# A change to a kernel

A Trainium2 kernel in raw Bass. Each change is traced through the code before it is run; then its result is given, and at the end why.

## The inputs

From the reference program:

~~~python
kernel_name = 'mk_conv_seq_d2_conv_nchw512_2d7994'
~~~

The reference program's inputs, by name, type and shape:

~~~text
x: float32 [8, 512, 32, 32]
L0_conv_gn_w: float32 [512]
L0_conv_gn_b: float32 [512]
L0_conv_qkv_w: float32 [1536, 512]
L0_conv_out_w: float32 [512, 512]
L0_conv_out_b: float32 [512]
L1_conv_gn_scale: float32 [512]
L1_conv_gn_bias: float32 [512]
L1_conv_wq: float32 [512, 512]
L1_conv_bq: float32 [512]
L1_conv_wk: float32 [512, 512]
L1_conv_bk: float32 [512]
L1_conv_wv: float32 [512, 512]
L1_conv_bv: float32 [512]
L1_conv_wp: float32 [512, 512]
L1_conv_bp: float32 [512]
~~~

## The kernel

This version passes the check below. Parts that the changes do not touch are left out, as marked.

~~~python
from contextlib import ExitStack
import concourse.bass as bass
from concourse import mybir
ALU = mybir.AluOpType
ACT = mybir.ActivationFunctionType
F32 = mybir.dt.float32
F32R = mybir.dt.float32r
AX_X = mybir.AxisListType.X
P = 128
B, C, N = 8, 512, 1024
KT = C // P
JT = N // P
HEADS, HD = 8, 64
PAIRS = HEADS // 2
QU = 256
TILES = QU // P
UNITS = N // QU
HALF = 512
TURNS = JT // 2
PROBS = 4
SCALE = float(C) ** -0.5
EPS0, EPS1 = 1e-5, 1e-6
GROUPS = 32
V_GNW, V_GNB, V_OB, V_GS, V_GB, V_BQ, V_BK, V_BV, V_BP = range(9)
W_QK, W_V, W_O, W_Q1, W_K1, W_P1, W_V1 = 0, 8, 12, 16, 20, 24, 28
CHUNKS = W_Q1
def f(ap):
    return ap.bitcast(F32)
def wait(eng, sem, value):
    if isinstance(value, int) and value <= 0:
        return
    eng.wait_ge(sem, value)
def wait_apart(eng, sem, value, passed):
    eng.wait_ge(sem, value)
    eng.sem_inc(passed, 1)
class Slots:
    def __init__(self, pre, items, act_kinds, dve_kinds, whole=None):
        self.pre, self.items = pre, items
        self.act_kinds, self.dve_kinds = act_kinds, dve_kinds
        self.pos = {it: n for n, it in enumerate(items)}
        self.act = self.running(items, act_kinds)
        self.dve = self.running(items, dve_kinds)
        self.pre_act = self.running(pre, act_kinds)
        self.pre_dve = self.running(pre, dve_kinds)
        w = whole or self
        self.per_full, self.per_act, self.per_dve = len(w.items), w.act[-1], w.dve[-1]
    @staticmethod
    def running(items, kinds):
        counts = [0]
        for it in items:
            counts.append(counts[-1] + (it[0] in kinds))
        return counts
    def slot(self, it):
        return self.pos[it] % 2
    def full(self, b, it):
        return b * self.per_full + (len(self.pre) + self.pos[it] + 1)
    def act_done(self, b, it):
        return b * self.per_act + (self.pre_act[-1] + self.act[self.pos[it] + 1])
    def dve_done(self, b, it):
        return b * self.per_dve + (self.pre_dve[-1] + self.dve[self.pos[it] + 1])
    def act_before(self, b):
        return b * self.per_act + self.pre_act[-1]
    def dve_before(self, b):
        return b * self.per_dve + self.pre_dve[-1]
    def wait_free(self, eng, act_released, dve_released, b, it):
# ... lines 66 to 75 left out
        if kind in self.act_kinds:
            wait(eng, act_released, b * self.per_act + act)
        if kind in self.dve_kinds:
            wait(eng, dve_released, b * self.per_dve + dve)
def over_batches(eng, body):
    body(0, False)
    with eng.Fori(1, B - 1, 1) as b:
        body(b, False)
    body(B - 1, True)
def split_weights(nc, x, w_in, v_in, t_in, scratch, w_m_dram, vecs, tables, b2, norm, n_hi, n_lo):
    with ExitStack() as ctx:
        def sb(name, shape, dt=F32):
            return ctx.enter_context(nc.sbuf_tensor(name, shape, dt))
        def sem(name):
            return ctx.enter_context(nc.semaphore(name))
# ... lines 91 to 96 left out
        both = sb("w_split", [P, 2, 4, 2, HALF], F32R)
        prod = ctx.enter_context(nc.psum_tensor("w_prod", [P, KT, HALF], F32))
        bias = ctx.enter_context(nc.psum_tensor("w_bias", [P, HALF], F32))
        group = ctx.enter_context(nc.psum_tensor("first_group", [P, 2, HALF], F32))
# ... lines 101 to 111 left out
            def load(g):
                sp.dma_start(raw[:, g % 2], w_in[:, 4 * g:4 * g + 4, :]).then_inc(loaded[g % 2], 16)
            def store(g):
                sp.wait_ge(lo_done, g + 1)
                sp.dma_start(scratch[:, 4 * g:4 * g + 4], f(both[:, g % 2])).then_inc(stored[g % 2], 16)
# ... lines 117 to 134 left out
        def _(act):
            def hi(g):
                act.wait_ge(loaded[g % 2], 16 * (g // 2 + 1))
                if g >= 2:
                    act.wait_ge(stored[g % 2], 16 * (g // 2))
                nc.scalar.activation(both[:, g % 2, :, 0, :], raw[:, g % 2], ACT.Copy).then_inc(hi_done, 1)
            hi(0)
            hi(1)
# ... lines 143 to 146 left out
            act.wait_ge(prod_done, 1)
            nc.scalar.activation(w_m[:], prod[:, :, :], ACT.Copy).then_inc(prod_copied, 1)
        @block.vector
        def _(dve):
            def lo(g):
                dve.wait_ge(hi_done, g + 1)
                nc.vector.tensor_tensor(both[:, g % 2, :, 1, :], raw[:, g % 2], f(both[:, g % 2, :, 0, :]),
                                        ALU.subtract).then_inc(lo_done, 1)
# ... lines 155 to 168 left out
            dve.wait_ge(bias_done, 1)
            nc.vector.tensor_tensor(b2[:], bias[:, 0:KT], vecs[:, V_BP, :], ALU.add).then_inc(b2_done, 1)
            dve.wait_ge(b2_done, 1)
        @block.tensor
# ... lines 173 to 187 left out
        @block.gpsimd
        def _(pool):
            pool.wait_ge(small_in, 32)
            norm.power(pool, group_read, 2)
            for ct in range(KT):
                norm.tile_lo(pool, 0, ct, first_x[:, ct], n_hi[:, ct], n_lo[:, ct])
class Norm:
    CHAIN = 6
# ... lines 196 to 216 left out
    def half_stats(self, ct, k, x):
        self.nc.vector.bn_stats(self.stats[:, ct, k, :], x[:, k * HALF:(k + 1) * HALF]).then_inc(self.halves, 1)
    def join_halves(self, dve, n, ct):
        v = self.nc.vector
        wait_apart(dve, self.halves, n * (2 * KT) + (2 * ct + 2), self.passed)
        v.bn_aggr(self.mv[:, ct, :], self.stats[:, ct].rearrange("p a b -> p (a b)")).then_inc(self.tiles, 1)
    def tile_stats(self, dve, n, ct, x):
        for k in range(2):
            self.half_stats(ct, k, x)
        self.join_halves(dve, n, ct)
    def mean_matmul(self, pe, n, out):
        pe.wait_ge(self.tiles, n * KT + KT)
        return self.nc.tensor.matmul(out, self.averager, self.mv[:, :, 0], start=True, stop=True)
    def after_means(self, dve, n, psum, released, released_count):
        v = self.nc.vector
        v.tensor_copy(self.gmean[:], psum).then_inc(released, 1)
        dve.wait_ge(released, released_count)
        dve.wait_ge(self.tiles, n * KT + KT)
        v.tensor_tensor(self.dev[:], self.mv[:, :, 0], self.gmean[:], ALU.subtract).then_inc(self.chain, 1)
        dve.wait_ge(self.chain, n * self.CHAIN + 1)
        v.tensor_tensor(self.var[:], self.dev[:], self.dev[:], ALU.mult).then_inc(self.chain, 1)
        dve.wait_ge(self.chain, n * self.CHAIN + 2)
        v.tensor_tensor(self.var[:], self.var[:], self.mv[:, :, 1], ALU.add).then_inc(self.chain, 1)
    def var_matmul(self, pe, n, out):
        pe.wait_ge(self.chain, n * self.CHAIN + 3)
        return self.nc.tensor.matmul(out, self.averager, self.var[:], start=True, stop=True)
    def after_vars(self, second, psum, released):
        self.nc.vector.tensor_scalar(self.vareps[:], psum, self.affine[second][2], None, ALU.add).then_inc(released, 1)
    def power(self, pool, released, released_count):
        pool.wait_ge(released, released_count)
        self.nc.gpsimd.tensor_tensor(self.rstd[:], self.vareps[:], self.minus_half, ALU.pow
                                     ).then_inc(self.rstd_ready, 1)
    def coefficients(self, dve, n, second):
        v = self.nc.vector
        weight, shift, _ = self.affine[second]
        dve.wait_ge(self.rstd_ready, n + 1)
        v.tensor_tensor(self.a[:], self.rstd[:], weight, ALU.mult).then_inc(self.chain, 1)
        dve.wait_ge(self.chain, n * self.CHAIN + 4)
        v.tensor_tensor(self.ma[:], self.gmean[:], self.a[:], ALU.mult).then_inc(self.chain, 1)
        dve.wait_ge(self.chain, n * self.CHAIN + 5)
        v.tensor_tensor(self.b[:], shift, self.ma[:], ALU.subtract).then_inc(self.chain, 1)
    def tile_hi(self, act, n, ct, x, out):
        act.wait_ge(self.chain, n * self.CHAIN + 6)
        self.nc.scalar.activation(out, x, ACT.Identity, bias=self.b[:, ct:ct + 1],
                                  scale=self.a[:, ct:ct + 1]).then_inc(self.hi_done, 1)
    def tile_mid(self, dve, n, ct, x):
        dve.wait_ge(self.chain, n * self.CHAIN + 6)
        dve.wait_ge(self.hi_done, n * KT + (ct + 1))
        self.nc.vector.tensor_scalar(x, x, self.a[:, ct:ct + 1], self.b[:, ct:ct + 1], ALU.mult, ALU.add
                                     ).then_inc(self.mid_done, 1)
    def tile_lo(self, pool, n, ct, x, hi, out):
        pool.wait_ge(self.mid_done, n * KT + (ct + 1))
        self.nc.gpsimd.tensor_tensor(out, x, f(hi), ALU.subtract).then_inc(self.lo_done, 1)
def three(nc, out, w_hi, w_lo, m_hi, m_lo, first, last):
    nc.tensor.matmul(out, w_hi, m_hi, start=first, stop=False)
    nc.tensor.matmul(out, w_hi, m_lo, start=False, stop=False)
    return nc.tensor.matmul(out, w_lo, m_hi, start=False, stop=last)
def attend_heads(nc, x, x1, scratch, vecs, ident, norm, n_hi, n_lo):
    with ExitStack() as ctx:
        def sb(name, shape, dt=F32):
            return ctx.enter_context(nc.sbuf_tensor(name, shape, dt))
        def sem(name):
            return ctx.enter_context(nc.semaphore(name))
        U = HEADS * UNITS
        TILES_KEPT = 6
        LAG = 2
        BEHIND = 3
        w_qk = sb("w_qk", [P, 2, 2, KT, P], F32R)
        w_vo = sb("w_vo", [P, 4, 2, HALF], F32R)
        vt = sb("vt", [P, JT, HEADS, P], F32R)
        q_st = sb("q_st", [P, 2, N], F32R)
        k_hi = sb("k_hi", [P, 2, N], F32R)
        k_lo = sb("k_lo", [P, 2, N], F32R)
        probs = sb("probs", [P, TILES_KEPT, N])
        pt_hi = sb("pt_hi", [P, TURNS, 2, QU], F32R)
        pt_lo = sb("pt_lo", [P, TURNS, 2, QU], F32R)
        side = sb("side", [P, 2, QU])
        o_mid = sb("o_mid", [P, 2, N])
        o_hi = sb("o_hi", [P, PAIRS, N], F32R)
        o_lo = sb("o_lo", [P, PAIRS, N], F32R)
        x_in = sb("x_in", [P, 2, N])
        neg_max = sb("neg_max", [P, TILES_KEPT])
        total = sb("total", [P, TILES_KEPT])
        inverse = sb("inverse", [P, TILES_KEPT])
        slot = ctx.enter_context(nc.psum_tensor("slot", [P, 2, 2 * HALF], F32))
        turn = ctx.enter_context(nc.psum_tensor("turn", [P, 2, 2, QU], F32))
        mix = ctx.enter_context(nc.psum_tensor("mix", [P, 2, HALF], F32))
        x_loaded = [sem("x_loaded0"), sem("x_loaded1")]
        qk_loaded = [sem("wqk_loaded0"), sem("wqk_loaded1")]
        v_loaded = [sem(f"wv_loaded{i}") for i in range(4)]
        o_loaded = [sem(f"wo_loaded{i}") for i in range(4)]
        r_loaded = [sem(f"residual_loaded{i}") for i in range(KT)]
        y_stored = [sem(f"y_stored{i}") for i in range(KT)]
        scale_passed = sem("scale_passed")
        zeroed = sem("zeroed")
        slot_full = sem("slot_full")
        act_released = sem("act_released")
        dve_released = sem("dve_released")
        q_hi_ready = sem("q_hi_ready")
        k_hi_twice = sem("k_hi_twice")
        max_ready = sem("max_ready")
        inverse_ready = sem("inverse_ready")
        probs_ready = sem("probs_ready")
        turn_full = sem("turn_full")
        turn_hi = sem("turn_hi")
        turn_lo = sem("turn_lo")
        mixed = sem("mixed")
        side_ready = sem("side_ready")
        mix_added = sem("mix_added")
        pair_hi = sem("pair_hi")
        pair_lo = sem("pair_lo")
        STATS_AT, MEANS_AT, VARS_AT, COEF_AT, NORM_AT = 4, 22, 24, 25, 27
        def projected_at(s):
            if s >= U:
                return HEADS, s - U
            if s % 2 == 0 and s // UNITS + 1 < HEADS:
                return s // UNITS + 1, (s % UNITS) // 2
            return None
        def order(last):
            items = []
            for s in range(U):
                items.append(("S", s, 0))
                if projected_at(s):
# ... lines 340 to 351 left out
        def x_count(b, k):
            return b * (8 * 2 * KT) + 16 * (k // 2 + 1)
        def x1_tile(m):
            return (4, 5, 2, 3)[m]
        block = ctx.enter_context(nc.Block())
        @block.sync
        def _(sp):
            def load_x(b, last, i):
                if last:
                    sp.wait_ge(y_stored[i], 16)
                source = x1[0] if last else x[b + 1]
                sp.dma_start(x_in[:, i % 2], source[i * P:(i + 1) * P, :]).then_inc(x_loaded[i % 2], 16)
            def load_qk(h):
                sp.dma_start(f(w_qk[:, h % 2].rearrange("p a k m -> p (a k m)")),
                             scratch[:, W_QK + h % HEADS].rearrange("p a n -> p (a n)")).then_inc(qk_loaded[h % 2], 16)
            def load_vo(c, chunk, loaded):
                sp.dma_start(f(w_vo[:, c]), scratch[:, chunk + c]).then_inc(loaded[c], 16)
            def k_hi_again(r, b, h, half):
                cols = slice(half * HALF, (half + 1) * HALF)
                sp.wait_ge(act_released, r.act_done(b, ("QK", h, half)) if h else 1 + half)
                sp.dma_start(f(k_hi[0:HD, h % 2, cols]), f(k_hi[HD:P, h % 2, cols])).then_inc(k_hi_twice, 16)
            for c in range(2):
                load_qk(c)
# ... lines 375 to 380 left out
                def store(m):
                    sp.wait_ge(dve_released, r.dve_done(b, ("OUT", m)))
                    sp.dma_start(x1[b, m * P:(m + 1) * P, :], probs[:, x1_tile(m), :]).then_inc(y_stored[m], 16)
# ... lines 384 to 432 left out
        def _(pe):
# ... lines 434 to 451 left out
            def body(b, last):
                r = ring_last if last else ring
                def project_v(i):
                    r.wait_free(pe, act_released, dve_released, b, ("V", i))
                    for kt in range(KT):
                        if i == 0:
                            pe.wait_ge(v_loaded[kt], b * 16 + 16)
                        for jj in range(2):
                            js = slice((2 * i + jj) * P, (2 * i + jj + 1) * P)
                            mm = three(nc, slot[:, r.slot(("V", i)), jj * HALF:(jj + 1) * HALF],
                                       n_hi[:, kt, js], n_lo[:, kt, js],
                                       w_vo[:, kt, 0, :], w_vo[:, kt, 1, :], kt == 0, kt == KT - 1)
                    mm.then_inc(slot_full, 1)
                def scores(u, t):
# ... lines 466 to 476 left out
                    for half in range(2):
                        cols = slice(half * HALF, (half + 1) * HALF)
                        out = slot[:, r.slot(("S", u, t)), cols]
                        nc.tensor.matmul(out, q_st[:, h % 2, at:at + P], k_hi[:, h % 2, cols], start=True, stop=False)
                        mm = nc.tensor.matmul(out, q_st[:, h % 2, at:at + P], k_lo[:, h % 2, cols],
                                              start=False, stop=True)
                    mm.then_inc(slot_full, 1)
                def turn_item(u, a):
                    if a == 0:
                        pe.wait_ge(probs_ready, b * (TILES * U) + TILES * (u + 1))
                    wait(pe, turn_lo, b * (TURNS * U) + (TURNS * u + a - 1))
                    for jj in range(2):
                        for t in range(TILES):
                            mm = nc.tensor.transpose(turn[:, a % 2, jj, t * P:(t + 1) * P],
                                                     probs[:, (TILES * u + t) % TILES_KEPT,
                                                           (2 * a + jj) * P:(2 * a + jj + 1) * P], ident)
                    mm.then_inc(turn_full, 1)
                def mix_item(k):
                    u, a = k // TURNS, k % TURNS
                    pe.wait_ge(turn_lo, b * (TURNS * U) + (k + 1))
                    if k == 0:
                        pe.wait_ge(dve_released, r.dve_done(b, ("V", JT // 2 - 1)))
                    if a == 0:
                        wait(pe, mix_added, b * U + (u - 1))
                    for n, part in enumerate((pt_hi, pt_lo)):
                        for jj in range(2):
                            mm = nc.tensor.matmul(mix[:, u % 2, 0:QU], vt[:, 2 * a + jj, u // UNITS, :], part[:, a, jj, :],
                                                  start=(n == 0 and a + jj == 0),
                                                  stop=(n == 1 and a == TURNS - 1 and jj == 1))
                    mm.then_inc(mixed, 1)
                def project_out(m, pairs):
                    if 0 in pairs:
                        r.wait_free(pe, act_released, dve_released, b, ("OUT", m))
                        pe.wait_ge(o_loaded[m], b * 16 + 16)
                    w = w_vo[:, m].rearrange("p a (k m) -> p a k m", k=KT)
                    for kt in pairs:
                        if m == 0:
                            pe.wait_ge(pair_lo, b * PAIRS + (kt + 1))
                        for half in range(2):
                            cols = slice(half * HALF, (half + 1) * HALF)
                            mm = three(nc, slot[:, r.slot(("OUT", m)), cols], w[:, 0, kt], w[:, 1, kt],
                                       o_hi[:, kt, cols], o_lo[:, kt, cols], kt == 0, kt == PAIRS - 1)
                    if PAIRS - 1 in pairs:
                        mm.then_inc(slot_full, 1)
                def group_stats(s, product):
                    r.wait_free(pe, act_released, dve_released, b, ("GN", s))
                    product(pe, b + 1, slot[:, r.slot(("GN", s)), 0:KT]).then_inc(slot_full, 1)
# ... lines 524 to 555 left out
        def _(act):
            def qk_hi(r, b, h, half):
                at = r.slot(("QK", h, half)) if h else half
                act.wait_ge(slot_full, r.full(b, ("QK", h, half)) if h else 1 + half)
                cols = slice(half * HALF, (half + 1) * HALF)
                nc.scalar.activation(q_st[0:HD, h % 2, cols], slot[0:HD, at, 0:HALF], ACT.Copy, scale=SCALE
                                     ).then_inc(q_hi_ready, 1)
                nc.scalar.activation(k_hi[HD:P, h % 2, cols], slot[HD:P, at, 0:HALF], ACT.Copy).then_inc(act_released, 1)
            for half in range(2):
                qk_hi(ring, 0, 0, half)
            def body(b, last):
                r = ring_last if last else ring
                def v_hi(i):
                    act.wait_ge(slot_full, r.full(b, ("V", i)))
                    for jj in range(2):
                        src = slot[:, r.slot(("V", i)), jj * HALF:(jj + 1) * HALF].rearrange("p (g e d) -> p g e d", g=PAIRS, e=2)
                        dst = vt[:, 2 * i + jj].rearrange("p (g e) (w d) -> p g (e w) d", e=2, w=2)[:, :, 0:4:3]
                        done = nc.scalar.activation(dst, src, ACT.Copy)
                    done.then_inc(act_released, 1)
                def exponentials(u, t):
                    i = TILES * u + t
                    act.wait_ge(max_ready, b * (TILES * U) + (i + 1))
                    wait(act, turn_full, b * (TURNS * U) + TURNS * (u - 2))
                    k = i % TILES_KEPT
                    for m in range(KT):
                        if i == x1_tile(m):
                            wait(act, y_stored[m], b * 16)
                    nc.scalar.activation(probs[:, k, :], slot[:, r.slot(("S", u, t)), :], ACT.Exp,
                                         bias=neg_max[:, k:k + 1], accum_out=total[:, k:k + 1]).then_inc(act_released, 1)
                def turn_his(u, a):
                    act.wait_ge(turn_full, b * (TURNS * U) + (TURNS * u + a + 1))
                    wait(act, mixed, b * (TURNS * U) + (TURNS * (u - 1) + a + 1))
                    nc.scalar.activation(pt_hi[:, a], turn[:, a % 2], ACT.Copy).then_inc(turn_hi, 1)
                def sides(u):
                    odd = (u // UNITS) % 2
                    to, frm = (slice(HD, P), slice(0, HD)) if odd else (slice(0, HD), slice(HD, P))
                    act.wait_ge(mixed, b * (TURNS * U) + TURNS * (u + 1))
                    wait(act, mix_added, b * U + (u - 1))
                    nc.scalar.activation(side[to, u % 2, :], mix[frm, u % 2, 0:QU], ACT.Copy).then_inc(side_ready, 1)
                def pair_his(u):
                    g = u // (2 * UNITS)
                    act.wait_ge(mix_added, b * U + (u + 1))
                    nc.scalar.activation(o_hi[:, g, :], o_mid[:, g % 2], ACT.Copy).then_inc(pair_hi, 1)
                for s in range(U + LAG + 2):
                    turned = LAG <= s < U + LAG
                    part = projected_at(s) if s < U + (0 if last else LAG) else None
                    if turned:
                        turn_his(s - LAG, 0)
                    if LAG < s <= U:
                        exponentials(s - 1, 1)
                    if turned:
                        turn_his(s - LAG, 1)
                    if s < U and part:
                        exponentials(s, 0)
                    if turned:
                        turn_his(s - LAG, 2)
                    if 0 <= s - LAG - 1 < U:
# ... lines 613 to 633 left out
        def _(dve):
            nc.vector.memset(f(k_lo[HD:P, :, :]), 0.0).then_inc(zeroed, 1)
            def qk_lo(r, b, h, half):
                at = r.slot(("QK", h, half)) if h else half
                dve.wait_ge(q_hi_ready, b * (2 * HEADS) + (2 * h + half + 1))
                s = slot[:, at, 0:HALF]
                cols = slice(half * HALF, (half + 1) * HALF)
                nc.vector.scalar_tensor_tensor(q_st[HD:P, h % 2, cols], s[0:HD], SCALE, f(q_st[0:HD, h % 2, cols]),
                                               ALU.mult, ALU.subtract)
                dve.wait_ge(act_released, r.act_done(b, ("QK", h, half)) if h else 1 + half)
                nc.vector.tensor_tensor(k_lo[0:HD, h % 2, cols], s[HD:P], f(k_hi[HD:P, h % 2, cols]), ALU.subtract
                                        ).then_inc(dve_released, 1)
            for half in range(2):
                qk_lo(ring, 0, 0, half)
            def body(b, last):
                r = ring_last if last else ring
                def v_lo(i):
                    dve.wait_ge(act_released, r.act_done(b, ("V", i)))
                    for jj in range(2):
                        src = slot[:, r.slot(("V", i)), jj * HALF:(jj + 1) * HALF].rearrange("p (g e d) -> p g e d", g=PAIRS, e=2)
                        heads = vt[:, 2 * i + jj].rearrange("p (g e) (w d) -> p g (e w) d", e=2, w=2)
                        done = nc.vector.tensor_tensor(heads[:, :, 1:3], src, f(heads[:, :, 0:4:3]), ALU.subtract)
                    done.then_inc(dve_released, 1)
                def maxima(u, t):
                    k = (TILES * u + t) % TILES_KEPT
                    dve.wait_ge(slot_full, r.full(b, ("S", u, t)))
                    nc.vector.tensor_reduce(neg_max[:, k:k + 1], slot[:, r.slot(("S", u, t)), :], AX_X, ALU.max,
                                            negate=True).then_inc(max_ready, 1)
                def inverses(u, t):
                    k = (TILES * u + t) % TILES_KEPT
                    dve.wait_ge(act_released, r.act_done(b, ("S", u, t)))
                    nc.vector.reciprocal(inverse[:, k:k + 1], total[:, k:k + 1]).then_inc(inverse_ready, 1)
                def turn_los(u, a):
                    dve.wait_ge(turn_hi, b * (TURNS * U) + (TURNS * u + a + 1))
                    nc.vector.tensor_tensor(pt_lo[:, a], turn[:, a % 2], f(pt_hi[:, a]), ALU.subtract).then_inc(turn_lo, 1)
                def add_sides(u):
                    own = slice(HD, P) if (u // UNITS) % 2 else slice(0, HD)
                    at = (u % UNITS) * QU
                    dve.wait_ge(side_ready, b * U + (u + 1))
                    g = u // (2 * UNITS)
                    if u % (2 * UNITS) == 0:
                        wait(dve, pair_lo, b * PAIRS + (g - 1))
                    nc.vector.tensor_tensor(o_mid[own, g % 2, at:at + QU], mix[own, u % 2, 0:QU], side[own, u % 2, :], ALU.add
                                            ).then_inc(mix_added, 1)
                def residual(m):
                    dve.wait_ge(slot_full, r.full(b, ("OUT", m)))
                    dve.wait_ge(r_loaded[m], b * 16 + 16)
                    y = probs[:, x1_tile(m), :]
                    nc.vector.scalar_tensor_tensor(y, slot[:, r.slot(("OUT", m)), :], vecs[:, V_OB, m:m + 1], y,
                                                   ALU.add, ALU.add).then_inc(dve_released, 1)
                for s in range(U + LAG + 2):
                    turned = LAG <= s < U + LAG
                    part = projected_at(s) if s < U + (0 if last else LAG) else None
                    if turned:
                        turn_los(s - LAG, 0)
                    if LAG < s <= U:
                        inverses(s - 1, 1)
                    if s < U:
                        maxima(s, 0)
                    if turned:
                        turn_los(s - LAG, 1)
                        if s < U and part:
                            inverses(s, 0)
                        turn_los(s - LAG, 2)
                    if 0 <= s - LAG - 1 < U:
                        add_sides(s - LAG - 1)
                    if s < U and not (part and turned):
                        inverses(s, 0)
                    if LAG <= s < U and not part:
                        maxima(s, 1)
                    if turned and s >= U:
                        turn_los(s - LAG, 3)
                    if part:
                        qk_lo(r, b, *part)
                    if turned and s < U:
                        turn_los(s - LAG, 3)
                    if LAG <= s < U and part:
                        maxima(s, 1)
                    if s < LAG:
                        maxima(s, 1)
                        inverses(s, 1)
# ... lines 715 to 731 left out
                        norm.coefficients(dve, b + 1, int(last))
                    if NORM_AT <= s < NORM_AT + KT:
                        norm.tile_mid(dve, b + 1, s - NORM_AT, x_in[:, (s - NORM_AT) % 2])
                for m in range(KT):
                    residual(m)
            over_batches(dve, body)
        @block.gpsimd
        def _(pool):
            def body(b, last):
                r = ring_last if last else ring
                def normalise(u, t):
                    k = (TILES * u + t) % TILES_KEPT
                    wait_apart(pool, inverse_ready, b * (TILES * U) + (TILES * u + t + 1), scale_passed)
                    nc.gpsimd.tensor_scalar(probs[:, k, :], probs[:, k, :], inverse[:, k:k + 1], 1.0,
                                            ALU.mult, ALU.mult).then_inc(probs_ready, 1)
                def pair_los(u):
                    g = u // (2 * UNITS)
                    pool.wait_ge(pair_hi, b * PAIRS + (g + 1))
                    nc.gpsimd.tensor_tensor(o_lo[:, g, :], o_mid[:, g % 2], f(o_hi[:, g, :]), ALU.subtract
                                            ).then_inc(pair_lo, 1)
                for s in range(U + LAG + 2):
                    if LAG < s <= U:
                        normalise(s - 1, 1)
                    if s < U:
                        normalise(s, 0)
                    if s < LAG:
                        normalise(s, 1)
                    if s >= LAG + 2 and (s - LAG - 2) % (2 * UNITS) == 2 * UNITS - 1:
                        pair_los(s - LAG - 2)
                    if s == VARS_AT:
                        norm.power(pool, dve_released, r.dve_done(b, ("GN", s)))
                    if NORM_AT <= s < NORM_AT + KT:
                        ct = s - NORM_AT
                        norm.tile_lo(pool, b + 1, ct, x_in[:, ct % 2], n_hi[:, ct], n_lo[:, ct])
            over_batches(pool, body)
def attend_single(nc, x1, out, w_in, w_m_dram, vecs, b2, ident, norm, n_hi, n_lo):
    with ExitStack() as ctx:
        def sb(name, shape, dt=F32):
            return ctx.enter_context(nc.sbuf_tensor(name, shape, dt))
        def sem(name):
            return ctx.enter_context(nc.semaphore(name))
        w_q = sb("w_q", [P, KT, 2, HALF], F32R)
        w_k = sb("w_k", [P, KT, 2, HALF], F32R)
        w_m = sb("w_m", [P, KT, 2, HALF], F32R)
# ... lines 776 to 778 left out
        v_lo = sb("v1_lo", [P, JT, C], F32R)
        q_hi = sb("q1_hi", [P, KT, QU], F32R)
        q_lo = sb("q1_lo", [P, KT, QU], F32R)
        probs = sb("probs1", [P, PROBS, N])
        pt_hi = sb("pt1_hi", [P, JT, QU], F32R)
        pt_lo = sb("pt1_lo", [P, JT, QU], F32R)
        x_in = sb("x1_in", [P, 2, N])
# ... lines 786 to 790 left out
        slot = ctx.enter_context(nc.psum_tensor("slot1", [P, 2, 2 * HALF], F32))
        turn = ctx.enter_context(nc.psum_tensor("turn1", [P, 2, 2, QU], F32))
        mix = ctx.enter_context(nc.psum_tensor("mix1", [P, 2, HALF], F32))
# ... lines 794 to 806 left out
        probs_ready = sem("probs1_ready")
# ... lines 808 to 811 left out
        mix_added = sem("mix1_added")
        U = UNITS
        MEANS_AT, VARS_AT = 1, 2
        def order(last):
            items = [("Q", 0), ("V", 0), ("V", 1)]
            for s in range(U):
                items += [("S", s, 0), ("S", s, 1)]
                if s + 1 < U:
                    items.append(("Q", s + 1))
                if s == 0:
                    items += [("V", 2), ("V", 3)]
                if not last and s in (MEANS_AT, VARS_AT):
                    items.append(("GN", s))
            return items if last else items + [("K", m) for m in range(KT)]
# ... lines 826 to 828 left out
        def x_count(b, k):
            return b * (8 * 2 * KT) + 16 * (k // 2 + 1)
        chunks = [(w, kt) for w in (w_k, w_q, w_m) for kt in range(KT)]
        STAGED = PROBS * N // HALF
        def staged(i):
            i %= STAGED
            return probs[:, i // 2, (i % 2) * HALF:(i % 2 + 1) * HALF]
        block = ctx.enter_context(nc.Block())
        @block.sync
        def _(sp):
            def load_x(b, i):
                sp.dma_start(x_in[:, i % 2], x1[b, i * P:(i + 1) * P, :]).then_inc(x_loaded[i % 2], 16)
# ... lines 841 to 845 left out
            def body(b, last):
                def residual(u):
                    wait(sp, y_stored[u % 2], b * 32 + 16 * (u // 2))
                    sp.dma_start(y[:, u % 2], x1[b, :, u * QU:(u + 1) * QU].rearrange("(k p) n -> p k n", p=P)
                                 ).then_inc(y_loaded[u % 2], 16)
                def store(u):
                    sp.wait_ge(mix_added, b * (KT * U) + KT * (u + 1))
                    sp.dma_start(out[b, :, u * QU:(u + 1) * QU].rearrange("(k p) n -> p k n", p=P), y[:, u % 2]
                                 ).then_inc(y_stored[u % 2], 16)
# ... lines 855 to 881 left out
        def _(pe):
# ... lines 883 to 903 left out
            def body(b, last):
                r = ring_last if last else ring
                def project_v(i):
                    r.wait_free(pe, act_released, dve_released, b, ("V", i))
                    for jj in range(2):
                        js = slice((2 * i + jj) * P, (2 * i + jj + 1) * P)
                        for kt in range(KT):
                            mm = three(nc, slot[:, r.slot(("V", i)), jj * HALF:(jj + 1) * HALF],
                                       n_hi[:, kt, js], n_lo[:, kt, js], w_m[:, kt, 0, :], w_m[:, kt, 1, :],
                                       kt == 0, kt == KT - 1)
                    mm.then_inc(slot_full, 1)
                def project_q(u):
                    r.wait_free(pe, act_released, dve_released, b, ("Q", u))
                    cols = slice(u * QU, (u + 1) * QU)
                    for m in range(KT):
                        for kt in range(KT):
                            ms = slice(m * P, (m + 1) * P)
                            mm = three(nc, slot[:, r.slot(("Q", u)), m * QU:(m + 1) * QU],
                                       w_q[:, kt, 0, ms], w_q[:, kt, 1, ms],
                                       n_hi[:, kt, cols], n_lo[:, kt, cols], kt == 0, kt == KT - 1)
                    mm.then_inc(slot_full, 1)
# ... lines 925 to 937 left out
                def turn_item(u, a):
                    if a == 0:
                        pe.wait_ge(probs_ready, b * (TILES * U) + TILES * (u + 1))
                    wait(pe, turn_lo, b * (TURNS * U) + (TURNS * u + a - 1))
                    for jj in range(2):
                        for t in range(TILES):
                            mm = nc.tensor.transpose(turn[:, a % 2, jj, t * P:(t + 1) * P],
                                                     probs[:, (TILES * u + t) % PROBS,
                                                           (2 * a + jj) * P:(2 * a + jj + 1) * P], ident)
                    mm.then_inc(turn_full, 1)
                def mixes(u):
                    pe.wait_ge(turn_lo, b * (TURNS * U) + TURNS * (u + 1))
                    if u == 0:
                        pe.wait_ge(dve_released, r.dve_done(b, ("V", 3)))
                    for ot in range(KT):
                        wait(pe, mix_added, b * (KT * U) + (KT * u + ot - 1))
                        os = slice(ot * P, (ot + 1) * P)
                        for j in range(JT):
                            mm = three(nc, mix[:, ot % 2, 0:QU], v_hi[:, j, os], v_lo[:, j, os], pt_hi[:, j, :], pt_lo[:, j, :],
                                       j == 0, j == JT - 1)
                        mm.then_inc(mix_full, 1)
                def group_stats(s, product):
                    r.wait_free(pe, act_released, dve_released, b, ("GN", s))
                    product(pe, b + (B + 1), slot[:, r.slot(("GN", s)), 0:KT]).then_inc(slot_full, 1)
# ... lines 962 to 991 left out
        def _(act):
            def split_hi(i):
                w, kt = chunks[i]
                act.wait_ge(w_loaded[i], 16)
                nc.scalar.activation(w[:, kt, 0, :], staged(i), ACT.Copy).then_inc(w_hi, 1)
            def k_his(r, b, m, n):
                at = m % 2 if n is b else r.slot(("K", m))
                act.wait_ge(slot_full, m + 1 if n is b else r.full(b, ("K", m)))
                nc.scalar.activation(k_hi[:, m], slot[:, at, :], ACT.Identity,
                                     bias=vecs[:, V_BK, m:m + 1]).then_inc(act_released, 1)
# ... lines 1002 to 1006 left out
            def body(b, last):
                r = ring_last if last else ring
                def v_his(i):
                    act.wait_ge(slot_full, r.full(b, ("V", i)))
                    nc.scalar.activation(v_hi[:, 2 * i:2 * i + 2].rearrange("p j c -> p (j c)"),
                                         slot[:, r.slot(("V", i)), :], ACT.Copy).then_inc(act_released, 1)
                def q_his(u):
                    act.wait_ge(slot_full, r.full(b, ("Q", u)))
                    for m in range(KT):
                        done = nc.scalar.activation(q_hi[:, m], slot[:, r.slot(("Q", u)), m * QU:(m + 1) * QU],
                                                    ACT.Identity, bias=vecs[:, V_BQ, m:m + 1])
                    done.then_inc(act_released, 1)
                def exponentials(u, t):
                    k = (TILES * u + t) % PROBS
                    act.wait_ge(max_ready, b * (TILES * U) + (TILES * u + t + 1))
                    wait(act, turn_full, b * (TURNS * U) + TURNS * (u - 1))
                    nc.scalar.activation(probs[:, k, :], slot[:, r.slot(("S", u, t)), :], ACT.Exp, scale=SCALE,
                                         bias=neg_max[:, k:k + 1], accum_out=total[:, k:k + 1]).then_inc(act_released, 1)
                def turn_his(u, a):
                    act.wait_ge(turn_full, b * (TURNS * U) + (TURNS * u + a + 1))
                    if a == 0:
                        wait(act, mix_full, b * (KT * U) + KT * u)
                    nc.scalar.activation(pt_hi[:, 2 * a:2 * a + 2, :], turn[:, a % 2], ACT.Copy).then_inc(turn_hi, 1)
                def next_norm(ct):
                    act.wait_ge(x_loaded[ct % 2], x_count(b, KT + ct))
                    norm.tile_hi(act, b + (B + 1), ct, x_in[:, ct % 2], n_hi[:, ct])
# ... lines 1033 to 1062 left out
        def _(dve):
            def split_lo(i):
                w, kt = chunks[i]
                dve.wait_ge(w_hi, i + 1)
                nc.vector.tensor_tensor(w[:, kt, 1, :], staged(i), f(w[:, kt, 0, :]), ALU.subtract).then_inc(w_lo, 1)
            def k_los(r, b, m, n):
                at = m % 2 if n is b else r.slot(("K", m))
                dve.wait_ge(act_released, m + 1 if n is b else r.act_done(b, ("K", m)))
                nc.vector.scalar_tensor_tensor(k_lo[:, m], slot[:, at, :], vecs[:, V_BK, m:m + 1],
                                               f(k_hi[:, m]), ALU.add, ALU.subtract).then_inc(dve_released, 1)
            for i in range(2 * KT):
                split_lo(i)
# ... lines 1075 to 1077 left out
            def body(b, last):
                r = ring_last if last else ring
                def v_los(i):
                    dve.wait_ge(act_released, r.act_done(b, ("V", i)))
                    nc.vector.tensor_tensor(v_lo[:, 2 * i:2 * i + 2].rearrange("p j c -> p (j c)"),
                                            slot[:, r.slot(("V", i)), :],
                                            f(v_hi[:, 2 * i:2 * i + 2].rearrange("p j c -> p (j c)")),
                                            ALU.subtract).then_inc(dve_released, 1)
                def q_los(u):
                    dve.wait_ge(act_released, r.act_done(b, ("Q", u)))
                    for m in range(KT):
                        done = nc.vector.scalar_tensor_tensor(
                            q_lo[:, m], slot[:, r.slot(("Q", u)), m * QU:(m + 1) * QU], vecs[:, V_BQ, m:m + 1],
                            f(q_hi[:, m]), ALU.add, ALU.subtract)
                    done.then_inc(dve_released, 1)
                def maxima(u, t):
                    k = (TILES * u + t) % PROBS
                    n = b * (TILES * U) + (TILES * u + t + 1)
                    dve.wait_ge(slot_full, r.full(b, ("S", u, t)))
                    nc.vector.tensor_reduce(neg_raw[:, k:k + 1], slot[:, r.slot(("S", u, t)), :], AX_X, ALU.max,
                                            negate=True).then_inc(raw_ready, 1)
                    dve.wait_ge(raw_ready, n)
                    nc.vector.tensor_scalar(neg_max[:, k:k + 1], neg_raw[:, k:k + 1], SCALE, None, ALU.mult
                                            ).then_inc(max_ready, 1)
                def inverses(u, t):
                    k = (TILES * u + t) % PROBS
                    dve.wait_ge(act_released, r.act_done(b, ("S", u, t)))
                    nc.vector.reciprocal(inverse[:, k:k + 1], total[:, k:k + 1]).then_inc(inverse_ready, 1)
                def turn_los(u, a):
                    dve.wait_ge(turn_hi, b * (TURNS * U) + (TURNS * u + a + 1))
                    nc.vector.tensor_tensor(pt_lo[:, 2 * a:2 * a + 2, :], turn[:, a % 2],
                                            f(pt_hi[:, 2 * a:2 * a + 2, :]), ALU.subtract).then_inc(turn_lo, 1)
                def finish(u):
                    dve.wait_ge(y_loaded[u % 2], b * 32 + 16 * (u // 2 + 1))
                    for ot in range(KT):
                        dve.wait_ge(mix_full, b * (KT * U) + (KT * u + ot + 1))
                        part = y[:, u % 2, ot]
                        nc.vector.scalar_tensor_tensor(part, mix[:, ot % 2, 0:QU], b2[:, ot:ot + 1], part, ALU.add, ALU.add
                                                       ).then_inc(mix_added, 1)
                def next_stats(i):
                    dve.wait_ge(x_loaded[i % 2], x_count(b, i))
                    norm.tile_stats(dve, b + (B + 1), i, x_in[:, i % 2])
# ... lines 1120 to 1167 left out
        @block.gpsimd
        def _(pool):
            def body(b, last):
                r = ring_last if last else ring
                def normalise(s, t):
                    k = (TILES * s + t) % PROBS
                    wait_apart(pool, inverse_ready, b * (TILES * U) + (TILES * s + t + 1), scale_passed)
                    nc.gpsimd.tensor_scalar(probs[:, k, :], probs[:, k, :], inverse[:, k:k + 1], 1.0,
                                            ALU.mult, ALU.mult).then_inc(probs_ready, 1)
                def next_norm(ct):
                    norm.tile_lo(pool, b + (B + 1), ct, x_in[:, ct % 2], n_hi[:, ct], n_lo[:, ct])
# ... lines 1179 to 1190 left out
def two_attentions(nc, x, w_in, v_in, t_in, out):
    x1 = nc.dram_tensor("x1", (B, C, N), F32, kind="Internal").ap()
    scratch = nc.dram_tensor("w_split_dram", (P, CHUNKS, 2, HALF), F32, kind="Internal").ap()
    w_m_dram = nc.dram_tensor("w_m_dram", (P, KT, C), F32, kind="Internal").ap()
    with ExitStack() as ctx:
        def sb(name, shape, dt=F32):
            return ctx.enter_context(nc.sbuf_tensor(name, shape, dt))
        def sem(name):
            return ctx.enter_context(nc.semaphore(name))
# ... lines 1200 to 1210 left out
def kernel(**inputs):
# ... lines 1212 to 1214 left out
    def host(name):
        return np.asarray(inputs[name])
    def contraction_first(wt):
        return wt.reshape(KT, P, -1).transpose(1, 0, 2)
# ... lines 1219 to 1234 left out
    for name, a in (("x", x), ("w_in", w_in), ("v_in", v_in), ("t_in", t_in)):
        arrays[name] = np.ascontiguousarray(a)
        args.append(nc.dram_tensor(name, a.shape, mybir.dt.from_np(a.dtype), kind="ExternalInput").ap())
    out = nc.dram_tensor("out", (B, C, N), F32, kind="ExternalOutput").ap()
# ... lines 1239 to 1242 left out
~~~

## The check

Each version is built for the chip and then run in the instruction-level simulator with its race detector on. The run must end, and the outputs must be finite and agree with the reference within bounds. A version can fail by a data race, a semaphore race, a deadlock, NaN or inf, wrong values, a read of memory that it has not written, or a refusal by the build. The simulator fills memory that was never written with NaN and refuses most reads of bytes that still belong to an earlier tile.

## Change 1, to the kernel above

~~~diff
--- before.py
+++ after.py
@@ -290,7 +290,7 @@
         probs = sb("probs", [P, TILES_KEPT, N])
         pt_hi = sb("pt_hi", [P, TURNS, 2, QU], F32R)
         pt_lo = sb("pt_lo", [P, TURNS, 2, QU], F32R)
-        side = sb("side", [P, 2, QU])
+        side = sb("side", [P, N])
         o_mid = sb("o_mid", [P, 2, N])
         o_hi = sb("o_hi", [P, PAIRS, N], F32R)
         o_lo = sb("o_lo", [P, PAIRS, N], F32R)
@@ -321,7 +321,7 @@
         turn_hi = sem("turn_hi")
         turn_lo = sem("turn_lo")
         mixed = sem("mixed")
-        side_ready = sem("side_ready")
+        mix_read = sem("mix_read")
         mix_added = sem("mix_added")
         pair_hi = sem("pair_hi")
         pair_lo = sem("pair_lo")
@@ -497,7 +497,7 @@
                     if k == 0:
                         pe.wait_ge(dve_released, r.dve_done(b, ("V", JT // 2 - 1)))
                     if a == 0:
-                        wait(pe, mix_added, b * U + (u - 1))
+                        wait(pe, mix_read, b * U + (u - 1))
                     for n, part in enumerate((pt_hi, pt_lo)):
                         for jj in range(2):
                             mm = nc.tensor.matmul(mix[:, u % 2, 0:QU], vt[:, 2 * a + jj, u // UNITS, :], part[:, a, jj, :],
@@ -588,13 +588,19 @@
                     nc.scalar.activation(pt_hi[:, a], turn[:, a % 2], ACT.Copy).then_inc(turn_hi, 1)
                 def sides(u):
                     odd = (u // UNITS) % 2
-                    to, frm = (slice(HD, P), slice(0, HD)) if odd else (slice(0, HD), slice(HD, P))
+                    own, other = (slice(HD, P), slice(0, HD)) if odd else (slice(0, HD), slice(HD, P))
+                    at = (u % UNITS) * QU
+                    g = u // (2 * UNITS)
                     act.wait_ge(mixed, b * (TURNS * U) + TURNS * (u + 1))
-                    wait(act, mix_added, b * U + (u - 1))
-                    nc.scalar.activation(side[to, u % 2, :], mix[frm, u % 2, 0:QU], ACT.Copy).then_inc(side_ready, 1)
+                    wait(act, mix_added, b * (PAIRS * UNITS) + (UNITS * (g - 1) + u % UNITS + 1))
+                    nc.scalar.activation(side[own, at:at + QU], mix[other, u % 2, 0:QU], ACT.Copy)
+                    if u % (2 * UNITS) == 0:
+                        wait(act, pair_lo, b * PAIRS + (g - 1))
+                    nc.scalar.activation(o_mid[own, g % 2, at:at + QU], mix[own, u % 2, 0:QU], ACT.Copy
+                                         ).then_inc(mix_read, 1)
                 def pair_his(u):
                     g = u // (2 * UNITS)
-                    act.wait_ge(mix_added, b * U + (u + 1))
+                    act.wait_ge(mix_added, b * (PAIRS * UNITS) + UNITS * (g + 1))
                     nc.scalar.activation(o_hi[:, g, :], o_mid[:, g % 2], ACT.Copy).then_inc(pair_hi, 1)
                 for s in range(U + LAG + 2):
                     turned = LAG <= s < U + LAG
@@ -666,15 +672,6 @@
                 def turn_los(u, a):
                     dve.wait_ge(turn_hi, b * (TURNS * U) + (TURNS * u + a + 1))
                     nc.vector.tensor_tensor(pt_lo[:, a], turn[:, a % 2], f(pt_hi[:, a]), ALU.subtract).then_inc(turn_lo, 1)
-                def add_sides(u):
-                    own = slice(HD, P) if (u // UNITS) % 2 else slice(0, HD)
-                    at = (u % UNITS) * QU
-                    dve.wait_ge(side_ready, b * U + (u + 1))
-                    g = u // (2 * UNITS)
-                    if u % (2 * UNITS) == 0:
-                        wait(dve, pair_lo, b * PAIRS + (g - 1))
-                    nc.vector.tensor_tensor(o_mid[own, g % 2, at:at + QU], mix[own, u % 2, 0:QU], side[own, u % 2, :], ALU.add
-                                            ).then_inc(mix_added, 1)
                 def residual(m):
                     dve.wait_ge(slot_full, r.full(b, ("OUT", m)))
                     dve.wait_ge(r_loaded[m], b * 16 + 16)
@@ -695,8 +692,6 @@
                         if s < U and part:
                             inverses(s, 0)
                         turn_los(s - LAG, 2)
-                    if 0 <= s - LAG - 1 < U:
-                        add_sides(s - LAG - 1)
                     if s < U and not (part and turned):
                         inverses(s, 0)
                     if LAG <= s < U and not part:
@@ -744,6 +739,12 @@
                     wait_apart(pool, inverse_ready, b * (TILES * U) + (TILES * u + t + 1), scale_passed)
                     nc.gpsimd.tensor_scalar(probs[:, k, :], probs[:, k, :], inverse[:, k:k + 1], 1.0,
                                             ALU.mult, ALU.mult).then_inc(probs_ready, 1)
+                def add_sides(u):
+                    g = u // (2 * UNITS)
+                    at = (u % UNITS) * QU
+                    mid = o_mid[:, g % 2, at:at + QU]
+                    pool.wait_ge(mix_read, b * U + (u + 1))
+                    nc.gpsimd.tensor_tensor(mid, mid, side[:, at:at + QU], ALU.add).then_inc(mix_added, 1)
                 def pair_los(u):
                     g = u // (2 * UNITS)
                     pool.wait_ge(pair_hi, b * PAIRS + (g + 1))
@@ -756,8 +757,10 @@
                         normalise(s, 0)
                     if s < LAG:
                         normalise(s, 1)
-                    if s >= LAG + 2 and (s - LAG - 2) % (2 * UNITS) == 2 * UNITS - 1:
-                        pair_los(s - LAG - 2)
+                    if 0 <= s - LAG - 1 < U and (s - LAG - 1) // UNITS % 2:
+                        add_sides(s - LAG - 1)
+                    if s >= LAG + 1 and (s - LAG - 1) % (2 * UNITS) == 2 * UNITS - 1:
+                        pair_los(s - LAG - 1)
                     if s == VARS_AT:
                         norm.power(pool, dve_released, r.dve_done(b, ("GN", s)))
                     if NORM_AT <= s < NORM_AT + KT:
~~~

### Trace

1. Diff, in order.
 - `side` goes from `[P, 2, QU]` to `[P, N]`, 2048 to 4096 B per partition.
 - Semaphore `side_ready` becomes `mix_read`.
 - PE `mix_item` waits on `mix_read` instead of `mix_added`.
 - ACT `sides` makes two copies: `mix[other]` to `side[own, at]`, and `mix[own]` to `o_mid[own, g % 2, at]`. It waits on `mix_added` and, at pair starts, `pair_lo`; the second copy increments `mix_read`.
 - ACT `pair_his` waits for a per-pair `mix_added` count.
 - DVE `add_sides` and its call go, with its waits on `side_ready` and `pair_lo`.
 - Pool gains `add_sides` over 128 partitions, for odd heads only; `pair_los` moves from `s-LAG-2` to `s-LAG-1`.

2. Space. Visible bytes in attend_heads: w_qk 8192, w_vo 16384, vt 32768, q_st/k_hi/k_lo 24576, probs 24576, pt_hi/pt_lo 16384, side 4096, o_mid 8192, o_hi/o_lo 32768, x_in 8192, three 24-byte columns 72. The sum is 176200. If the outer `n_hi` and `n_lo` are `[P, KT, N]`, as their indexing suggests, they add 32768, giving 208968. The Trainium skill puts usable space at about 208 KiB. That leaves about 3,900 B for the identity, averager, vecs and Norm's small tiles. Visible shapes suggest 512 + 512 + 144 + about 400. Their declarations, in two_attentions and `__init__`, are left out, so this fits by estimate, with a small residual risk.

3. Operand legality. ACT already copied between partition halves out of `mix`; the new copy stays on its own half and writes fp32 SBUF. Pool's `tensor_tensor(mid, mid, side[:, at:at + QU], ALU.add)` has all three operands in SBUF, `[128, 256]` fp32. GpSimd has no PSUM route, and none is used here. Legal.

4. Values. U = 32, UNITS = 4, pair g covers u = 8g..8g+7. For u = 0, even head: own = 0:64, side[0:64, 0:256] = mix[64:128], o_mid[0:64, 0, 0:256] = mix[0:64]. For u = 4, odd: own = 64:128, the same columns. Pool `add_sides(4)` then adds all 128 partitions of columns 0:256. Middle, u = 13: g = 1, at = 256, odd, so columns 256:512 are added once u = 9 and u = 13 have filled both halves. Last, u = 31: g = 3, o_mid slot 1, columns 768:1024. The sum per half is the old `mix[own] + side[own]`. Every byte read has been written by then.

5. Are both halves ready when Pool reads? `pool.wait_ge(mix_read, b * U + (u + 1))` counts every unit up to u, including u-4. Only the second copy carries the increment; does that cover the first? The Trainium skill calls ACT's queue strict FIFO, though issue order alone would not prove completion. `v_hi` increments only on the last of two copies while `v_lo` reads both results, so this checker accepts ACT completion in order. `qk_lo` shows the same on DVE with a wait between the two instructions, which corresponds to the `pair_lo` wait here. Closed.

6. Mix bank reuse. For u = 2 at b = 0, PE waits `mix_read >= 1`, so both reads of mix[0] by `sides(0)` are over. For u = 0 at b = 1, the value is 31, so u = 30 is read. DVE no longer touches these banks, so ACT and PE alone alternate. No bank conflict.

7. Side reuse. `wait(act, mix_added, b * (PAIRS * UNITS) + (UNITS * (g - 1) + u % UNITS + 1))`. There are 16 adds per batch. At b = 0, g = 0 the values are -3..0 and are skipped. u = 8 needs 1, which is add_sides(4). u = 27 needs 16-8+3+1 = 12, the last unit of pair 2. At b = 1, u = 0 needs 13, pair 3's first add. The odd-head half of the columns has the same last reader, so the same count covers it.

8. o_mid reuse. At u = 16, `pair_lo >= 1`: pair 0 is finished in slot 0. At b = 1, u = 0: 3, pair 2. u = 8 at b = 1 needs 4, pair 3. Units 1..7 of a pair follow that wait on ACT. `pair_his` reads o_mid for pair g-2 earlier, and `pair_lo` implies `pair_hi`. Pool's in-place write for the new pair sits behind `mix_read`. Ordered.

9. pair_his and pair_los. `pair_his` needs b*16 + 4(g+1): pair 0 needs 4, pair 3 needs 16. Does Pool read its own fresh o_mid without ordering? The skill warns that consecutive Pool instructions are no barrier between Q7 cores. `pair_los` waits for `pair_hi`, which follows `mix_added` for all four adds, so a semaphore path exists; lanes also stay within each core's partitions.

10. Could Pool's new waits make a cycle? Pool runs `add_sides(u)` at s = u+3 after `normalise(s-1,1)` and `normalise(s,0)`. At s = 10, u = 7: `sides(7)` needs mix items of unit 7, whose transposes used probabilities normalised long before; with BEHIND = 3 the neighbouring turn items are of unit 8, normalised by Pool iteration 9. `normalise(10,0)` needs `exponentials(10,0)`; projected_at(10) = (3, 1), so ACT runs it before line 612. s = 18 and 26 also have a part; s = 34 has no normalise.

11. `pair_los(7)` now blocks Pool at s = 10. The call of `pair_his` is in left-out lines of ACT's body. If it is at s = 10, step 10 covers it. If at s = 11, ACT needs turns of unit 9, hence `normalise(9,1)`, which Pool issues at s = 10 before `pair_los`. The exponentials there need no later Pool work. At s = 26, `tile_lo` begins only at 27, and ACT's `tile_hi` does not need it first. At s = 24 `add_sides(21)` precedes `norm.power`; DVE needs that result only at 25. No cycle appears.

12. Orders lost with DVE's block. DVE used to pass `pair_lo` and `side_ready`. `inverse[k]` reuse six tiles later is ordered through `act_released`, then ACT's `turn_full` wait, then PE's `probs_ready`. `pt_lo` reuse goes through ACT's `mixed` wait and `turn_hi`. `vt` reuse goes through `slot_full` after PE's mixes. o_hi reuse across batches goes through `mixed`, `mix_read`, `mix_added`. None leaned on the removed waits.

13. Weighing. `mix_read` has ACT alone as incrementer, and `mix_added` has Pool alone, each in program order. The riskiest new access is Pool's in-place add on o_mid and side across two heads; `pool.wait_ge(mix_read, b * U + (u + 1))` and ACT's `mix_added` and `pair_lo` waits close it. Remaining doubts are the unseen place of `pair_his` and the space estimate. The forecast is a pass.

Verdict before the run: it passes the check (chance of passing: 86 in 100).

### Result

The version passed the check.

## Why change 1 passed

A near version failed with a data race:

~~~text
RaceCondition: Serialization hazard (Pool instruction with Q7 core 4 reading SBUF partitions 64-79 then Pool instruction with Q7 core 0 reading SBUF partitions 64-79): the earlier instruction is Pool instruction #30 and engine Pool is only synchronized with Pool instructions through #26 when the current instruction issues; two Q7 cores both reading, or both writing, the same 16 SBUF partitions at the same time can corrupt data and hang the Pool engine (seen on trn2 hardware). Make the Pool engine wait for the earlier instruction's completion before it issues the current one.
Earlier instruction:
[cut]
~~~

From that version to this one:

~~~diff
--- before.py
+++ after.py
@@ -291,5 +291,5 @@
         pt_hi = sb("pt_hi", [P, TURNS, 2, QU], F32R)
         pt_lo = sb("pt_lo", [P, TURNS, 2, QU], F32R)
-        side = sb("side", [P, 2, QU])
+        side = sb("side", [P, N])
         o_mid = sb("o_mid", [P, 2, N])
         o_hi = sb("o_hi", [P, PAIRS, N], F32R)
@@ -593,6 +593,6 @@
                     g = u // (2 * UNITS)
                     act.wait_ge(mixed, b * (TURNS * U) + TURNS * (u + 1))
-                    wait(act, mix_added, b * U + (u - 1))
-                    nc.scalar.activation(side[own, u % 2, :], mix[other, u % 2, 0:QU], ACT.Copy)
+                    wait(act, mix_added, b * (PAIRS * UNITS) + (UNITS * (g - 1) + u % UNITS + 1))
+                    nc.scalar.activation(side[own, at:at + QU], mix[other, u % 2, 0:QU], ACT.Copy)
                     if u % (2 * UNITS) == 0:
                         wait(act, pair_lo, b * PAIRS + (g - 1))
@@ -601,5 +601,5 @@
                 def pair_his(u):
                     g = u // (2 * UNITS)
-                    act.wait_ge(mix_added, b * U + (u + 1))
+                    act.wait_ge(mix_added, b * (PAIRS * UNITS) + UNITS * (g + 1))
                     nc.scalar.activation(o_hi[:, g, :], o_mid[:, g % 2], ACT.Copy).then_inc(pair_hi, 1)
                 for s in range(U + LAG + 2):
@@ -741,9 +741,9 @@
                                             ALU.mult, ALU.mult).then_inc(probs_ready, 1)
                 def add_sides(u):
-                    own = slice(HD, P) if (u // UNITS) % 2 else slice(0, HD)
+                    g = u // (2 * UNITS)
                     at = (u % UNITS) * QU
-                    mid = o_mid[own, (u // (2 * UNITS)) % 2, at:at + QU]
+                    mid = o_mid[:, g % 2, at:at + QU]
                     pool.wait_ge(mix_read, b * U + (u + 1))
-                    nc.gpsimd.tensor_tensor(mid, mid, side[own, u % 2, :], ALU.add).then_inc(mix_added, 1)
+                    nc.gpsimd.tensor_tensor(mid, mid, side[:, at:at + QU], ALU.add).then_inc(mix_added, 1)
                 def pair_los(u):
                     g = u // (2 * UNITS)
@@ -758,5 +758,5 @@
                     if s < LAG:
                         normalise(s, 1)
-                    if 0 <= s - LAG - 1 < U:
+                    if 0 <= s - LAG - 1 < U and (s - LAG - 1) // UNITS % 2:
                         add_sides(s - LAG - 1)
                     if s >= LAG + 1 and (s - LAG - 1) % (2 * UNITS) == 2 * UNITS - 1:
~~~

The easiest place to break was the new Pool instruction. Neighbouring Pool instructions that both read, or both write, overlapping partitions must start those operands at the same partition, or be separated by a wait for the earlier one's completion or an explicit drain. The message states the rule: two Q7 cores that read, or write, the same 16 partitions at once are a hazard. Cores are counted from the operand's start partition.

In the near version `add_sides` used `own = slice(HD, P) if (u // UNITS) % 2 else slice(0, HD)`. For an odd head the operand starts at partition 64, so core 0 serves 64-79. A neighbouring 128-partition instruction such as `normalise` on `probs[:, k, :]` serves 64-79 with core 4. The message shows core 4 then core 0 on exactly those partitions, with Pool synchronized only through #26 while the earlier instruction is #30. The earlier one is likely a `normalise`; the message does not name it.

The passing version uses `mid = o_mid[:, g % 2, at:at + QU]` and `side[:, at:at + QU]`. Both start at partition 0 and span 128, like `normalise` and `pair_los`, so each core keeps its own 16 partitions. That needs `side` widened to `[P, N]`, the call limited to odd heads, and counts of 16 adds per batch: `b * (PAIRS * UNITS)` in `sides` and `pair_his`. All these counts agree.

On a chip. No chip run of this version is shown, and a pass in the simulator leaves that open.

The trace in hindsight. The trace recorded the deciding fact without isolating it: step 4 says Pool "adds all 128 partitions", and step 9 says "lanes also stay within each core's partitions". It used that only for read-after-write between `add_sides` and `pair_los`. Step 3 checked memory and shape but not the start partition against neighbours, and step 13 credited the semaphore waits alone. So the case was half reached.

The counts recompute: 16 adds per batch, 12 for u = 27, 13 for u = 0 at b = 1, 176200 visible bytes. Step 2 rested on left-out declarations and step 11 on the unseen call of `pair_his`; the pass settles that the build found space and the simulated run ended.

To carry over. When elementwise work moves to Pool, compare each operand's start partition with those of the Pool instructions beside it: a 64-start operand after a 128-partition one, both read or both written, puts two Q7 cores on the same partitions unless Pool waits for completion, or drains, between them.
